# A change to a kernel

A Trainium2 kernel in raw Bass. Each change is traced through the code before it is run; then its result is given, and at the end why.

## The inputs

From the reference program:

~~~python
kernel_name = 'mk_cond_resid_d2_seqx_r4_4a3a72'
~~~

The reference program's inputs, by name, type and shape:

~~~text
x: float32 [32, 64, 512]
cond_2048: float32 [32, 512]
L0_cond_W_ih: float32 [512, 1536]
L0_cond_W_hh: float32 [512, 1536]
L0_cond_b_ih: float32 [1536]
L0_cond_b_hh: float32 [1536]
L1_cond_rms_weight: float32 [512]
L1_cond_Wk: float32 [512, 512]
L1_cond_Wo: float32 [512, 512]
L1_cond_ln_gamma: float32 [512]
L1_cond_ln_beta: float32 [512]
~~~

## The kernel

This version passes the check below. Parts that the changes do not touch are left out, as marked.

~~~python
from contextlib import ExitStack
import concourse.bass as bass
from concourse import mybir
F32 = mybir.dt.float32
F32R = mybir.dt.float32r
ALU = mybir.AluOpType
ACT = mybir.ActivationFunctionType
AX = mybir.AxisListType
B, T, D = 32, 64, 512
P = 128
NJ = D // P
G3 = 3 * P
Q = P // B
NQ = T // Q
S = 8
NB = T // S
C = 16
DVE_SHARE = 6
DVE_SQUARES = ((S, S + DVE_SHARE), (0, DVE_SHARE))
EPS = 1e-6
def gru_block_attention(nc, x_rec_d, x_t_d, cond_d, w_ih_d, w_hh_d, b_ih_d, b_hh_d, rms_d, wk_t_d, wo_t_d, gamma_d,
                        beta_d, out):
    ctx = ExitStack()
    with ctx:
        def sb(name, shape, dt=F32):
            return ctx.enter_context(nc.sbuf_tensor(name, shape, dt))
        def pb(name):
            return ctx.enter_context(nc.psum_tensor(name, [P, 512], F32))
        def sem(name):
            return ctx.enter_context(nc.semaphore(name))
# ... lines 31 to 34 left out
        wo_t = sb("wo_t", [P, NJ, D])
        b_in = sb("b_in", [P, 3 * D])
        ident = sb("ident", [P, P])
        same_b = sb("same_b", [P, P])
# ... lines 39 to 43 left out
        half = sb("half", [P, 2])
        bhh_n = sb("bhh_n", [P, P])
        x_t = sb("x_t", [P, NJ, P])
        xt_hi = sb("xt_hi", [P, NJ, P], F32R)
        xt_lo = sb("xt_lo", [P, NJ, P], F32R)
        gi_tok = sb("gi_tok", [P, 2, G3])
        gi = sb("gi", [P, 2, Q * G3])
        hist = sb("hist", [P, S, P])
        h_t = sb("h_t", [P, P])
# ... lines 53 to 55 left out
        x1 = sb("x1", [P, Q, P])
        sums = sb("sums", [P, Q])
        keys_sq, keys_wq = sb("keys_sq", [P, D]), sb("keys_wq", [P, D])
        bs = sb("bs", [P, 2, P])
        h_sum = sb("h_sum", [P, P])
        br_cur, br_turned = sb("br_cur", [P, P]), sb("br_turned", [P, P])
        xb_all = sb("xb_all", [P, T, P])
        cx_all = sb("cx_all", [P, T, P])
        br_all = sb("br_all", [P, NB * P])
        br_t = sb("br_t", [P, NJ, NB * B])
        scalar_warm = sb("scalar_warm", [P, 1])
        wo_sum = sb("wo_sum", [P, NJ])
        key_ss, key_dot = sb("key_ss", [P, 2]), sb("key_dot", [P, 2])
        key_rms, score = sb("key_rms", [P, 2]), sb("score", [P, 2])
        score_n = sb("score_n", [P, 2, NJ])
        bias_rows = xb_all[0:2 * NJ, 48:52, :].rearrange("p t u -> p (t u)")
        q_row, q_row_rec = keys_sq[:], keys_wq[:, 0:P]
        end = w_hh[:].rearrange("p k n -> p (k n)")
        att_w = end[:, 0:7 * P].rearrange("p (n u) -> p n u", u=P)
        att_first, att_t = (end[:, c * P:(c + 1) * P] for c in range(7, 9))
        cp = end[:, 10 * P:11 * P]
        squares = end[:, 11 * P:27 * P].rearrange("p (t u) -> p t u", u=P)
        dve_squares = end[:, 27 * P:39 * P].rearrange("p (t u) -> p t u", u=P)
        sumsq, var, dev, rstd, fix = (end[:, 39 * P + c * T:39 * P + (c + 1) * T] for c in range(5))
        small = end[:, 39 * P + 5 * T:]
        last_key = small[:, 0:2]
        last_var, last_rms, neg_max, prob_sum, top_max, denom = (small[:, c:c + 1] for c in range(2, 8))
        top = small[:, 8:10]
        share = small[:, 10:12]
        probs = small[:, 16:16 + NB - 1]
        w_stage = xb_all[:, 0:48, :].rearrange("p t u -> p (t u)").rearrange("p (k n) -> p k n", k=NJ)
        x_t_first = cx_all[:, 0:NJ, :]
        pick = cx_all[0:2 * NJ, 2 * NJ:3 * NJ, :]
        own_rows = cx_all[0:2 * NJ, 3 * NJ + 1, :]
        zeros = cx_all[:, 3 * NJ, :]
        bias_rec = cx_all[:, 4 * NJ:5 * NJ, :].rearrange("p t u -> p (t u)")
        gates_ps, keys_ps = pb("gates_ps"), pb("keys_ps")
        gi_ps = [pb("gi_ps0"), pb("gi_ps1")]
        small_ps, third_ps, fourth_ps = pb("small_ps"), pb("third_ps"), pb("fourth_ps")
        bias_ps = [gates_ps, gi_ps[0], gi_ps[1], small_ps]
        first_ps = [pb("first_ps"), keys_ps, third_ps, fourth_ps]
        w_ih_in = [sem(f"w_ih_in{k}") for k in range(NJ)]
        w_hh_in = [sem(f"w_hh_in{k}") for k in range(NJ)]
        bias_in, consts_in, wk_in, wo_in, h0_in, x_first_in = (
            sem("bias_in"), sem("consts_in"), sem("wk_in"), sem("wo_in"), sem("h0_in"), sem("x_first_in"))
        x_t_ready = sem("x_t_ready")
        x_res_ready = sem("x_res_ready")
        gi_moved = [sem("gi_moved0"), sem("gi_moved1")]
        warmed, bias_spread, bias_laid, bias_kept = sem("warmed"), sem("bias_spread"), sem("bias_laid"), sem("bias_kept")
        first_seeded, pe_warmed, zeros_made = sem("first_seeded"), sem("pe_warmed"), sem("zeros_made")
        bias_made, made, pick_made = sem("bias_made"), sem("made"), sem("pick_made")
        w_hi_ready, w_lo_ready = sem("w_hi_ready"), sem("w_lo_ready")
        b_in_ready, wq_ready = sem("b_in_ready"), sem("wq_ready")
        x_hi_ready, x_lo_ready = sem("x_hi_ready"), sem("x_lo_ready")
        gi_done, gi_tok_ready = sem("gi_done"), sem("gi_tok_ready")
        gates_ready, ht_ready = sem("gates_ready"), sem("ht_ready")
        seeded = sem("seeded")
        n_pre_ready = [sem("n_pre_ready0"), sem("n_pre_ready1")]
        rz_ready, n_ready = sem("rz_ready"), sem("n_ready")
        rh_ready = sem("rh_ready")
        terms_ready = sem("terms_ready")
        h_ready = sem("h_ready")
        x1_ready, sums_ready, mean_ready, cx_ready = (
            sem("x1_ready"), sem("sums_ready"), sem("mean_ready"), sem("cx_ready"))
# ... lines 120 to 139 left out
        def wait(eng, s, value):
            if not (isinstance(value, int) and value <= 0):
                eng.wait_ge(s, value)
        def chunk(w, k, j):
            return w[:, k, :].rearrange("p (g j u) -> p j g u", g=3, j=NJ)[:, j]
        def gi_cols(j):
            return slice(j * G3, (j + 1) * G3)
        def gates_bank(t):
            return first_ps[t] if isinstance(t, int) and t < Q else gates_ps
        def over_steps(row, steps=Q):
            return row[:, None, :].broadcast_to([P, steps, P])
        u_ps = {2: [gates_ps, third_ps], 3: [gi_ps[0], gi_ps[1], keys_ps, fourth_ps]}
        def u_of(c, t):
            if c == 3 or c == 2 and t < S:
                return u_ps[c][t // Q][:, (t % Q) * P:(t % Q + 1) * P]
            return cx_all[:, c * C + t, :]
        def u_count(c, t):
            if c == 0:
                return u_dve, t // Q + 1
            if c == 3 or c == 2 and t < S:
                return u_pe, (c - 2) * 2 + t // Q + 1
            return u_pool, c + t // S
        block = ctx.enter_context(nc.Block())
        @block.sync
        def _(sp):
            def move_gi(i, s):
                idx, pos = i * S + s + 5, s + 5
                q, j = i * 2 + pos // Q, pos % Q
                slot, tok = (pos // Q) % 2, pos % 2
                wait(sp, gi_tok_ready, idx + 1 - Q)
                if j == 0 and not (isinstance(q, int) and q < 3):
                    wait(sp, x1_ready, q - 1)
                sp.dma_start(gi[j * B:(j + 1) * B, slot, :], gi_tok[:, tok, :]).then_inc(gi_moved[tok], 16)
            def load_ahead(quad):
                wait(sp, x_lo_ready, quad - 1)
                sp.dma_start(x_t[:], x_t_d[:, bass.ds(quad * NJ, NJ), :]).then_inc(x_t_ready, 16)
            def load_residual(quad):
                wait(sp, xb_ready, quad)
                wait(sp, cx_ready, quad)
                wait(sp, bs_ready, quad)
                sp.dma_start(x1[:], x_rec_d[:, bass.ds(quad * Q, Q), :]).then_inc(x_res_ready, 16)
            def steps(i, first=False, last=False):
                for s in range(S):
                    if first and s == 3:
                        sp.dma_start(wo_t[:], wo_t_d.rearrange("(k p) n -> p k n", p=P)).then_inc(wo_in, 16)
                    if first and s == 7:
                        sp.dma_start(wk_t[:], wk_t_d.rearrange("(k p) n -> p k n", p=P)).then_inc(wk_in, 16)
                    if s % Q == 0 and not last:
                        load_ahead(i * 2 + s // Q + 2)
                    if s % Q == 2:
                        load_residual(i * 2 + s // Q)
                    if not (last and i * S + s + 5 >= T):
                        move_gi(i, s)
            def load_w_ih(k):
                sp.dma_start(w_stage[:, k, :], w_ih_d[k * P:(k + 1) * P, :]).then_inc(w_ih_in[k], 16)
            def load_w_hh(k):
                sp.dma_start(w_hh[:, k, :], w_hh_d[k * P:(k + 1) * P, :]).then_inc(w_hh_in[k], 16)
            sp.wait_ge(bias_made, 1)
            sp.dma_start(bias_rows[0:NJ, 0:G3], b_ih_d).then_inc(bias_in, 16)
            sp.dma_start(bias_rows[NJ:2 * NJ, P:], b_hh_d).then_inc(bias_in, 16)
            sp.dma_start(x_t_first, x_t_d[:, 0:NJ, :]).then_inc(x_first_in, 16)
            load_w_ih(0)
            sp.dma_start(hist[:, S - 1, :], cond_d).then_inc(h0_in, 16)
            load_w_ih(1)
            load_w_ih(2)
            sp.wait_ge(w_ih_in[0], 16)
            load_w_ih(3)
            load_ahead(1)
            sp.wait_ge(w_ih_in[1], 16)
            load_w_hh(0)
            sp.wait_ge(w_ih_in[2], 16)
            load_w_hh(1)
            sp.wait_ge(w_ih_in[3], 16)
            load_w_hh(2)
            load_w_hh(3)
            move_gi(0, -1)
            steps(0, first=True)
            with sp.Fori(1, NB - 1) as i:
                steps(i)
            steps(NB - 1, last=True)
            def store(first, end_):
                sp.dma_start(out[:, first:end_, :], cx_all[:, first:end_, :]).then_inc(out_stored, 16)
            for c in range(NB - 1):
                wait(sp, out_pool, c + 1)
                store(c * S, (c + 1) * S)
            for c in range(2):
                wait(sp, out_dve, c + 1)
                store(T - S + c * Q, T - S + (c + 1) * Q)
            sp.wait_ge(out_stored, 16 * (NB + 1))
        @block.gpsimd
        def _(pool):
            pool.memset(bias_rows, 0.0).then_inc(bias_made, 1)
            pool.memset(pick, 0.0).then_inc(pick_made, 1)
            pool.memset(own_rows, 0.0).then_inc(pick_made, 1)
            own = own_rows.rearrange("p (j b) -> p j b", j=NJ)
            for half_ in range(2):
                pool.wait_ge(pick_made, 2 + 2 * half_)
                pool.affine_select(out=own, in_=own, compare_op=ALU.not_equal, fill=1.0, base=-NJ * half_,
                                   pattern=[[-1, NJ], [0, B]], channel_multiplier=1).then_inc(pick_made, 1)
                pool.affine_select(out=pick, in_=pick, compare_op=ALU.not_equal, fill=1.0, base=-NJ * half_,
                                   pattern=[[-1, NJ], [0, P]], channel_multiplier=1).then_inc(pick_made, 1)
            pool.memset(ident[:], 0.0).then_inc(made, 1)
            pool.memset(same_b[:], 0.0).then_inc(made, 1)
            pool.memset(own_n[:], 0.0).then_inc(made, 1)
            pool.memset(half[:], -0.5).then_inc(made, 1)
            pool.memset(key_ss[:], 0.0).then_inc(made, 1)
            pool.memset(key_dot[:], 0.0).then_inc(made, 1)
            pool.wait_ge(made, 6)
            pool.affine_select(out=ident[:], in_=ident[:], compare_op=ALU.not_equal, fill=1.0, base=0,
                               pattern=[[-1, P]], channel_multiplier=1).then_inc(made, 1)
            for g in range(NJ):
                rows = slice(g * B, (g + 1) * B)
                v = same_b[rows, :].rearrange("p (j b) -> p j b", j=NJ)
                pool.wait_ge(made, 7 + 2 * g)
                pool.affine_select(out=v, in_=v, compare_op=ALU.not_equal, fill=1.0, base=0,
                                   pattern=[[0, NJ], [-1, B]], channel_multiplier=1).then_inc(made, 1)
                pool.wait_ge(made, 8 + 2 * g)
                pool.memset(own_n[rows, g:g + 1], 1.0).then_inc(made, 1)
            def quad_work(quad):
                wait(pool, x1_ready, quad + 1)
                pool.tensor_tensor(xb_all[:, bass.ds(quad * Q, Q), :], x1[:], over_steps(beta),
                                   ALU.add).then_inc(xb_ready, 1)
            def save_block(nb):
                wait(pool, turned_ready, nb + 1)
                pool.tensor_copy(br_all[:, bass.ds(nb * P, P)], br_cur[:])
                pool.tensor_copy(br_t[:, :, bass.ds(nb * B, B)],
                                 br_turned[:].rearrange("p (k b) -> p k b", k=NJ)).then_inc(br_saved, 1)
            pool.wait_ge(w_hh_in[NJ - 1], 16)
            for tile, chunks in ((gamma[:], gamma_d.rearrange("(j u) -> j u", j=NJ)),
                                 (beta[:], beta_d.rearrange("(j u) -> j u", j=NJ)),
                                 (wq_rec[:], rms_d.rearrange("(j u) -> j u", j=NJ)),
                                 (q_row_rec, cond_d.rearrange("(j b) u -> j b u", j=NJ)[:, 1, :])):
                pool.dma_start(tile, chunks[:, None, :].broadcast_to([NJ, B, P])).then_inc(consts_in, 16)
            pool.dma_start(q_row.rearrange("p (j u) -> p j u", j=NJ),
                           cond_d.rearrange("(j b) u -> b j u", j=NJ)[1:2].broadcast_to([P, NJ, P])
                           ).then_inc(consts_in, 16)
            pool.dma_start(wq[:], rms_d[None, :].broadcast_to([P, D])).then_inc(consts_in, 16)
            pool.wait_ge(consts_in, 16 * 6)
            quad_work(0)
            with pool.Fori(1, NB) as i:
                quad_work(i * 2 - 1)
                save_block(i - 1)
                quad_work(i * 2)
# ... lines 283 to 288 left out
            for c in (2, 3, 5):
                v = cx_all[:, c * S:(c + 1) * S, :]
                pool.tensor_tensor(v, v, over_steps(cp, S), ALU.add).then_inc(u_pool, 1)
            for c in range(NB - 1):
                pool.wait_ge(scaled, c + 1)
                v = cx_all[:, c * S:(c + 1) * S, :]
                pool.tensor_tensor(v, v, xb_all[:, c * S:(c + 1) * S, :], ALU.add).then_inc(out_pool, 1)
        @block.scalar
        def _(act):
            def split_x(quad):
                wait(act, x_t_ready, quad * 16)
                wait(act, gi_done, (quad - 1) * Q)
                act.activation(xt_hi[:], x_t[:], ACT.Copy).then_inc(x_hi_ready, 1)
            act.wait_ge(zeros_made, 1)
            act.activation(scalar_warm[:], zeros[:, 0:1], ACT.Sigmoid).then_inc(warmed, 1)
            act.wait_ge(bias_laid, 1)
            act.activation(bias_rec, first_ps[0][:], ACT.Copy).then_inc(bias_kept, 1)
            act.wait_ge(bias_kept, 1)
            act.activation(bhh_n[:], bias_rec[:, 3 * P:], ACT.Copy)
            act.wait_ge(pe_warmed, Q)
            for t in (1, 3):
                act.activation(first_ps[t][:], bias_rec, ACT.Copy).then_inc(first_seeded, 1)
            for k in range(NJ):
                act.wait_ge(w_ih_in[k], 16)
                act.activation(w_ih_hi[:, k, :], w_stage[:, k, :], ACT.Copy).then_inc(w_hi_ready, 1)
            split_x(1)
            for j in range(NJ):
                act.wait_ge(bias_spread, j + 1)
                act.activation(b_in[:, gi_cols(j)], bias_ps[j][:, 0:G3], ACT.Copy).then_inc(b_in_ready, 1)
            def seed_n():
                act.activation(gates_ps[:, 3 * P:], bhh_n[:], ACT.Copy).then_inc(seeded, 1)
            def seed_rz(i, s, t):
                if s % Q == 0:
                    for tok in range(2):
                        wait(act, gi_moved[tok], (i * 2 + s // Q) * 32)
                first = (s % Q) * G3
                act.activation(gates_ps[:, P:3 * P], gi[:, (s // Q) % 2, first + P:first + G3], ACT.Copy
                               ).then_inc(seeded, 1)
            def square_keys(group):
                rows = slice(0, (4 - group) * B)
                act.wait_ge(keys_ready, group + 1)
                act.activation(keys_sq[rows, :], gi_ps[group][rows, :], ACT.Square,
                               accum_out=key_ss[rows, group:group + 1]).then_inc(key_sq_ready, 1)
            def sum_wo(first):
                act.wait_ge(wo_in, 16)
                for k in (first, first + 1):
                    ins = act.activation(wo_t[:, k, :], wo_t[:, k, :], ACT.Copy, accum_out=wo_sum[:, k:k + 1])
                ins.then_inc(wo_summed, 1)
            def centre_wo(first):
                if first == 0:
                    act.wait_ge(wo_summed, 2)
                    act.activation(wo_sum[:], wo_sum[:], ACT.Copy, scale=-1.0 / D).then_inc(wo_summed, 1)
                act.wait_ge(wo_summed, 3)
                for k in (first, first + 1):
                    ins = act.activation(wo_t[:, k, :], wo_t[:, k, :], ACT.Identity, bias=wo_sum[:, k:k + 1])
                ins.then_inc(wo_centred, 1)
            def step(i, s, last=False):
                t = i * S + s
                wait(act, gates_ready, t + 1)
                act.activation(rz[:], gates_bank(t)[:, P:3 * P], ACT.Sigmoid).then_inc(rz_ready, 1)
                seeds = not (last and s == S - 1) and not (isinstance(t, int) and t < Q - 1)
                if seeds:
                    wait(act, rh_ready, t + 1)
                    seed_n()
                for number, c in enumerate((slice(0, B), slice(B, P))):
                    wait(act, n_pre_ready[number], t + 1)
                    act.activation(n[:, c], n[:, c], ACT.Tanh).then_inc(n_ready, 1)
                if seeds:
                    seed_rz(i, s + 1, t + 1)
                if s % Q == 2 and not last:
                    split_x(i * 2 + s // Q + 2)
                if last and s < 2:
                    sum_wo(2 * s)
                if last and s in (2, 3):
                    centre_wo(2 * (s - 2))
                if last and s in (4, 6):
                    square_keys(s // 2 - 2)
# ... lines 366 to 370 left out
            for s in range(S):
                step(NB - 1, s, last=True)
            act.wait_ge(max_ready, 1)
            act.activation(probs, fourth_ps[:, 0:NB - 1], ACT.Exp, bias=neg_max[:, 0:1],
# ... lines 375 to 385 left out
            act.wait_ge(share_ready, 1)
            act.activation(scalar_warm[:], prob_sum, ACT.Sqrt).then_inc(warmed, 1)
            def square(c, first, end_):
                for t in range(first, end_):
                    if t == first or t % Q == 0:
                        act.wait_ge(*u_count(c, t))
                    if c and t == first:
                        act.wait_ge(act_squared, c)
                    ins = act.activation(squares[:, t, :], u_of(c, t), ACT.Square,
                                         accum_out=sumsq[:, c * C + t:c * C + t + 1])
                if end_ == C:
                    ins.then_inc(act_squared, 1)
            def deviation(c):
                act.wait_ge(var_ready, c + 1)
                act.activation(dev[:, c * C:(c + 1) * C], var[:, c * C:(c + 1) * C], ACT.Sqrt).then_inc(dev_ready, 1)
            def divide(c, first, end_):
                act.wait_ge(refine_step, 5 * c + 5)
                for t in range(first, end_):
                    ins = act.activation(cx_all[:, c * C + t, :], u_of(c, t), ACT.Identity,
                                         scale=rstd[:, c * C + t:c * C + t + 1])
                    if t % Q == Q - 1:
                        ins.then_inc(act_scaled, 1)
# ... lines 408 to 423 left out
        def _(pe):
            def gi_chunk(idx, pos, quad):
                tok, j = pos % 2, pos % Q
                if j == 0:
                    wait(pe, x_lo_ready, quad)
                wait(pe, gi_tok_ready, idx - 1 - Q)
                for k in range(NJ):
                    for a, w in ((xt_hi, w_ih_hi), (xt_hi, w_ih_lo), (xt_lo, w_ih_hi)):
                        mm = pe.matmul(gi_ps[tok][:, 0:G3], a[:, k, :], w[:, k, gi_cols(j)],
                                       start=(k == 0 and a is xt_hi and w is w_ih_hi),
                                       stop=(k == NJ - 1 and a is xt_lo))
                mm.then_inc(gi_done, 1)
            def keys(group, part):
                if part == 0:
                    pe.wait_ge(gi_tok_ready, T - 1 - Q + group)
                    pe.wait_ge(wk_in, 16)
                    pe.wait_ge(br_saved, (4, NB - 1)[group])
                rows = slice(0, (4 - group) * B)
                for k in range(part * 2, part * 2 + 2):
                    mm = pe.matmul(gi_ps[group][rows, :], br_t[:, k, group * P:group * P + (4 - group) * B],
                                   wk_t[:, k, :], start=(k == 0), stop=(k == NJ - 1))
                if part == 1:
                    mm.then_inc(keys_ready, 1)
            def quad_mean(quad):
                wait(pe, sums_ready, quad + 1)
                wait(pe, cx_ready, quad)
                pe.matmul(small_ps[:, 0:Q], same_b[:], sums[:], start=True, stop=True).then_inc(mean_ready, 1)
            def step(i, s, first=False, last=False):
                t = i * S + s
                if not (isinstance(t, int) and t < Q):
                    wait(pe, seeded, t * 2 + 2 - 2 * Q)
                for k in range(NJ):
                    if k < 3:
                        wait(pe, ht_ready, t * 3 + k + 1)
                    if first and s == 0:
                        pe.wait_ge(w_hh_in[k], 16)
                    for j in range(NJ):
                        mm = pe.matmul(gates_bank(t)[j * B:(j + 1) * B, P:], h_t[:, k * B:(k + 1) * B],
                                       chunk(w_hh, k, j), start=False, stop=(k == NJ - 1), skip_group_check=True)
                mm.then_inc(gates_ready, 1)
                if not (last and t + 5 >= T):
                    gi_chunk(t + 5, s + 5, i * 2 + (s + 5) // Q)
                if last and 3 <= s < S - 1:
                    keys((s - 3) // 2, (s - 3) % 2)
                if s % Q == 0 and not (first and s == 0):
                    quad_mean(i * 2 + s // Q - 1)
            pe.wait_ge(zeros_made, 2)
            for t in (1, 3, 2, 0):
                pe.matmul(first_ps[t][:], xt_hi[:, 0, :], xt_hi[:], start=True, stop=True).then_inc(pe_warmed, 1)
            pe.wait_ge(pick_made, 6)
            pe.wait_ge(bias_in, 32)
            pe.matmul(first_ps[0][:], own_rows, bias_rows, start=True, stop=True).then_inc(bias_laid, 1)
            pe.wait_ge(x_first_in, 16)
            for k in range(NJ):
                pe.wait_ge(w_ih_in[k], 16)
                for t in range(Q):
                    if k == 0 and t == 0:
                        pe.wait_ge(bias_kept, 1)
                    if k == 0 and t == 1:
                        pe.wait_ge(first_seeded, Q - 1)
                    for j in range(NJ):
                        pe.matmul(first_ps[t][j * B:(j + 1) * B, 0:G3], x_t_first[:, k, t::Q],
                                  w_stage[:, k, gi_cols(j)], start=False, stop=False, skip_group_check=True)
            for j in range(NJ):
                pe.matmul(bias_ps[j][:], pick[:, j, :], bias_rows, start=True, stop=True).then_inc(bias_spread, 1)
            pe.wait_ge(made, 6 + 1 + 2 * NJ)
            pe.wait_ge(b_in_ready, NJ)
            gi_chunk(Q, Q, 1)
            for s in range(S):
                step(0, s, first=True)
            with pe.Fori(1, NB - 1) as i:
                for s in range(S):
                    step(i, s)
            for s in range(S):
                step(NB - 1, s, last=True)
            pe.wait_ge(score_ready, 1)
            pe.matmul(fourth_ps[:, 0:NB], same_b[:], score_n[:].rearrange("p h n -> p (h n)"),
                      start=True, stop=True).then_inc(scores_ps_ready, 1)
            def recurrence_layout(dst, stationary, w, ks=range(NJ)):
                for k in ks:
                    for j in range(NJ):
                        mm = pe.matmul(dst[j * B:(j + 1) * B, 0:P], stationary[:, k * B:(k + 1) * B],
                                       w[:, k, j * P:(j + 1) * P], start=(k == 0), stop=(k == NJ - 1))
                return mm
            for _ in range(12):
                pe.matmul(third_ps[:, 0:G3], xt_hi[:, 0, :], w_ih_hi[:, 0, 0:G3], start=True, stop=True)
            pe.wait_ge(turned_ready, NB)
            recurrence_layout(keys_ps, br_turned, wk_t).then_inc(last_keys_ready, 1)
            pe.wait_ge(wo_centred, 2)
            recurrence_layout(gates_ps, br_turned, wo_t, (0, 1))
            quad_mean(NQ - 1)
            pe.wait_ge(last_dot_ready, 1)
            pe.wait_ge(last_sq_ready, 1)
            pe.matmul(third_ps[:, 0:2], same_b[:], last_key, start=True, stop=True).then_inc(last_sums_ready, 1)
            recurrence_layout(gates_ps, br_turned, wo_t, (2, 3)).then_inc(last_proj_ready, 1)
            pe.wait_ge(att_t_ready, 1)
            recurrence_layout(gi_ps[0], att_t, wo_t).then_inc(first_proj_ready, 1)
            def add_cp(c, number):
                bank, first_step = u_ps[c][number], c * C + number * Q
                pe.matmul(bank[:], ident[:], cx_all[:, first_step:first_step + Q, :], start=True, stop=False)
                pe.matmul(bank[:], ident[:], over_steps(cp), start=False, stop=True).then_inc(u_pe, 1)
            def spread_var(c):
                pe.wait_ge(act_squared, c + 1)
                if c < 2:
                    pe.wait_ge(dve_squared, (c + 1) * DVE_SHARE)
                wait(pe, var_ready, c)
                pe.matmul(small_ps[:, c * C:(c + 1) * C], same_b[:], sumsq[:, c * C:(c + 1) * C], start=True, stop=True
                          ).then_inc(var_summed, 1)
            pe.wait_ge(cx_ready, NQ)
# ... lines 533 to 543 left out
        def _(dve):
            def split_x(quad):
                wait(dve, x_hi_ready, quad)
                dve.tensor_tensor(xt_lo[:], x_t[:], xt_hi[:].bitcast(F32), ALU.subtract).then_inc(x_lo_ready, 1)
            def keep_gi(idx, pos):
                tok, j = pos % 2, pos % Q
                wait(dve, gi_done, idx + 1 - Q)
                wait(dve, gi_moved[tok], (idx - tok - Q) * 8)
                dve.tensor_tensor(gi_tok[:, tok, :], gi_ps[tok][:, 0:G3], b_in[:, gi_cols(j)],
                                  ALU.add).then_inc(gi_tok_ready, 1)
            parts = (slice(0, B), slice(B, 2 * B), slice(2 * B, P))
            first, rest = parts[0], slice(B, P)
            def take_n(number):
                c = parts[number]
                dve.scalar_tensor_tensor(out=n[:, c], in0=z[:, c], scalar=1.0, in1=n[:, c],
                                         op0=ALU.subtract, op1=ALU.mult).then_inc(terms_ready, 1)
            def add_terms(t, s, number):
                wait(dve, terms_ready, t * 5 + 3 + number)
                c = parts[number]
                dve.tensor_tensor(hist[:, s, c], zh[:, c], n[:, c], ALU.subtract).then_inc(h_ready, 1)
            def turn_state(t, s, number):
                wait(dve, h_ready, t * 3 + 1 + number)
                c = parts[number]
                dve.transpose(h_t[:, c], hist[:, s, c]).then_inc(ht_ready, 1)
            def quad_sum(slot, quad):
                wait(dve, x_res_ready, (quad + 1) * 16)
                wait(dve, xb_ready, quad)
                wait(dve, h_ready, quad * (3 * Q) + 3 * Q)
                dve.tensor_tensor(x1[:], hist[:, Q * slot:Q * slot + Q, :], x1[:], ALU.add
                                  ).then_inc(x1_ready, 1)
            def quad_partial_sums(quad):
                wait(dve, x1_ready, quad + 1)
                dve.tensor_reduce(sums[:], x1[:], AX.X, ALU.add).then_inc(sums_ready, 1)
            def quad_centre(quad):
                wait(dve, mean_ready, quad + 1)
                dve.scalar_tensor_tensor(out=cx_all[:, bass.ds(quad * Q, Q), :],
                                         in0=small_ps[:, 0:Q, None].broadcast_to([P, Q, P]),
                                         scalar=-1.0 / D, in1=x1[:], op0=ALU.mult, op1=ALU.add
                                         ).then_inc(cx_ready, 1)
            def quad_steps_sum(slot):
                dve.tensor_reduce(bs[:, slot, :], x1[:].rearrange("p t u -> p u t"), AX.X, ALU.add
                                  ).then_inc(bs_ready, 1)
            def block_sum(nb):
                wait(dve, bs_ready, nb * 2 + 2)
                dve.tensor_tensor(br_cur[:], bs[:, 0, :], bs[:, 1, :], ALU.add).then_inc(br_ready, 1)
                wait(dve, br_ready, nb + 1)
                dve.transpose(br_turned[:], br_cur[:]).then_inc(turned_ready, 1)
            def keys_dot(group):
                rows = slice(0, (4 - group) * B)
                dve.wait_ge(key_sq_ready, group + 1)
                wait(dve, key_dot_ready, group)
                dve.tensor_tensor_reduce(keys_wq[rows, :], gi_ps[group][rows, :], wq[rows, :], 1.0, 0.0, ALU.mult,
                                         ALU.add, key_dot[rows, group:group + 1]).then_inc(key_dot_ready, 1)
            def sum_ahead():
                dve.wait_ge(x_res_ready, NQ * 16)
                dve.tensor_reduce(bs[:, 1, :], x1[:].rearrange("p t u -> p u t"), AX.X, ALU.add).then_inc(pre_step, 1)
                dve.wait_ge(h_ready, 3 * T - 3)
                dve.tensor_reduce(h_sum[:], hist[:, Q:S - 1, :].rearrange("p t u -> p u t"), AX.X, ALU.add
                                  ).then_inc(pre_step, 1)
                keys_dot(1)
                dve.wait_ge(pre_step, 2)
                dve.tensor_tensor(bs[:, 1, :], bs[:, 1, :], h_sum[:], ALU.add).then_inc(pre_step, 1)
                dve.tensor_scalar(key_ss[:], key_ss[:], 1.0 / D, EPS, ALU.mult, ALU.add).then_inc(key_var_ready, 1)
                dve.wait_ge(pre_step, 3)
                dve.tensor_tensor(bs[:, 1, :], bs[:, 1, :], bs[:, 0, :], ALU.add).then_inc(pre_step, 1)
                dve.wait_ge(br_saved, NB - 1)
                dve.wait_ge(pre_step, 4)
            def score_keys():
                dve.wait_ge(key_rms_ready, 1)
                dve.wait_ge(key_dot_ready, 2)
                dve.tensor_tensor(score[:], key_dot[:], key_rms[:], ALU.mult).then_inc(key_dot_ready, 1)
                dve.wait_ge(key_dot_ready, 3)
                dve.tensor_tensor(score_n[:], score[:, :, None].broadcast_to([P, 2, NJ]),
                                  own_n[:, None, :].broadcast_to([P, 2, NJ]), ALU.mult).then_inc(score_ready, 1)
            def step(i, s, peeled=False, last=False):
                t = i * S + s
                slot, tt = s // Q, s % Q
                quad = i * 2 + slot
                wait(dve, rz_ready, t + 1)
                bank = gates_bank(t)
                i_n = bank[:, 0:P] if bank is not gates_ps else gi[:, slot, tt * G3:tt * G3 + P]
                dve.tensor_tensor(r, bank[:, 3 * P:], r, ALU.mult).then_inc(rh_ready, 1)
                before = hist[:, (s - 1) % S, :]
                dve.tensor_tensor(zh[:, first], z[:, first], before[:, first], ALU.mult).then_inc(terms_ready, 1)
                wait(dve, rh_ready, t + 1)
                for number, c in enumerate((first, rest)):
                    dve.tensor_tensor(n[:, c], r[:, c], i_n[:, c], ALU.add).then_inc(n_pre_ready[number], 1)
                dve.tensor_tensor(zh[:, rest], z[:, rest], before[:, rest], ALU.mult).then_inc(terms_ready, 1)
                turned = not (last and s == S - 1)
                wait(dve, n_ready, t * 2 + 1)
                take_n(0)
                add_terms(t, s, 0)
                if turned:
                    turn_state(t, s, 0)
                wait(dve, n_ready, t * 2 + 2)
                take_n(1)
                take_n(2)
                add_terms(t, s, 1)
                add_terms(t, s, 2)
                if not turned:
                    return
                turn_state(t, s, 1)
                turn_state(t, s, 2)
                if not (last and t + 5 >= T):
                    keep_gi(t + 5, s + 5)
                if tt == 2 and not last:
                    split_x(quad + 2)
                if peeled and s < 3:
                    return
                done = (s + 1) // Q - 1
                dslot, dquad = done % 2, i * 2 + done
                if (s + 1) % Q == 0:
                    quad_sum(dslot, dquad)
                    quad_partial_sums(dquad)
                if (s + 1) % Q == 1:
                    quad_centre(dquad)
                if (s + 1) % Q == 2:
                    quad_steps_sum(dslot)
                if (s + 1) % Q == 3 and dslot == 1:
                    block_sum(i - 1)
                if last and s == 4:
                    keys_dot(0)
                if last and s == 6:
                    sum_ahead()
                    score_keys()
            def split_w(k):
                dve.wait_ge(w_hi_ready, k + 1)
                dve.tensor_tensor(w_ih_lo[:, k, :], w_stage[:, k, :], w_ih_hi[:, k, :].bitcast(F32),
                                  ALU.subtract).then_inc(w_lo_ready, 1)
            dve.memset(zeros, 0.0).then_inc(zeros_made, 1)
            dve.wait_ge(zeros_made, 1)
            dve.tensor_copy(xt_hi[:], zeros[:, None, :].broadcast_to([P, NJ, P])).then_inc(zeros_made, 1)
            dve.wait_ge(bias_kept, 1)
            dve.wait_ge(pe_warmed, Q)
            dve.tensor_copy(first_ps[2][:], bias_rec).then_inc(first_seeded, 1)
            dve.wait_ge(h0_in, 16)
            for c in parts:
                dve.transpose(h_t[:, c], hist[:, S - 1, c]).then_inc(ht_ready, 1)
            for k in range(NJ):
                split_w(k)
            split_x(1)
            dve.wait_ge(b_in_ready, NJ)
            keep_gi(Q, Q)
            for s in range(S):
                step(0, s, peeled=True)
                if s == 6:
                    dve.wait_ge(consts_in, 16 * 6)
                    dve.tensor_tensor(wq[:], wq[:], q_row, ALU.mult).then_inc(wq_ready, 1)
                    dve.tensor_tensor(wq_rec[:], wq_rec[:], q_row_rec, ALU.mult).then_inc(wq_ready, 1)
            with dve.Fori(1, NB - 1) as i:
                for s in range(S):
                    step(i, s)
            for s in range(S):
                step(NB - 1, s, last=True)
            dve.wait_ge(h_ready, 3 * T)
            dve.tensor_tensor(br_cur[:], bs[:, 1, :], hist[:, S - 1, :], ALU.add).then_inc(br_ready, 1)
            dve.wait_ge(br_ready, NB)
            dve.transpose(br_turned[:], br_cur[:]).then_inc(turned_ready, 1)
            dve.wait_ge(scores_ps_ready, 1)
            dve.tensor_reduce(top[:, 0:1], fourth_ps[:, 0:NB - 1], AX.X, ALU.max).then_inc(top_step, 1)
            dve.tensor_reduce(neg_max, fourth_ps[:, 0:NB - 1], AX.X, ALU.max, negate=True).then_inc(max_ready, 1)
            quad_sum(1, NQ - 1)
            dve.wait_ge(probs_ready, 1)
            dve.tensor_tensor(att_w, br_all[:, 0:(NB - 1) * P].rearrange("p (n u) -> p n u", u=P),
                              probs[:, :, None].broadcast_to([P, NB - 1, P]), ALU.mult).then_inc(att_step, 1)
            dve.wait_ge(wq_ready, 2)
            dve.wait_ge(last_keys_ready, 1)
            dve.tensor_tensor_reduce(keys_wq[:, 0:P], keys_ps[:, 0:P], wq_rec[:], 1.0, 0.0, ALU.mult, ALU.add,
                                     last_key[:, 1:2]).then_inc(last_dot_ready, 1)
            dve.wait_ge(att_step, 1)
            dve.tensor_reduce(att_first, att_w.rearrange("p n u -> p u n"), AX.X, ALU.add).then_inc(att_step, 1)
            dve.wait_ge(last_sums_ready, 1)
            dve.tensor_scalar(last_var, third_ps[:, 0:1], 1.0 / D, EPS, ALU.mult, ALU.add
                              ).then_inc(last_var_ready, 1)
            dve.wait_ge(att_step, 2)
# ... lines 719 to 724 left out
            dve.wait_ge(top_step, 3)
            dve.tensor_scalar(top, top, top_max[:, 0:1], None, ALU.subtract).then_inc(top_step, 1)
            dve.wait_ge(share_ready, 1)
            dve.wait_ge(last_proj_ready, 1)
            dve.tensor_scalar(cp, gates_ps[:, 0:P], share[:, 1:2], None, ALU.mult).then_inc(cp_step, 1)
            dve.scalar_tensor_tensor(out=denom, in0=prob_sum, scalar=share[:, 0:1], in1=share[:, 1:2],
                                     op0=ALU.mult, op1=ALU.add).then_inc(denom_step, 1)
            dve.wait_ge(first_proj_ready, 1)
            dve.wait_ge(cp_step, 1)
            dve.scalar_tensor_tensor(out=cp, in0=gi_ps[0][:, 0:P], scalar=share[:, 0:1], in1=cp,
                                     op0=ALU.mult, op1=ALU.add).then_inc(cp_step, 1)
            dve.wait_ge(denom_step, 1)
            dve.reciprocal(denom, denom).then_inc(denom_step, 1)
            dve.wait_ge(cp_step, 2)
            dve.wait_ge(denom_step, 2)
            dve.tensor_scalar(cp, cp, denom[:, 0:1], None, ALU.mult).then_inc(cp_ready, 1)
            def dve_square(c, first, end_):
                dve.wait_ge(*u_count(c, end_ - 1))
                for t in range(first, end_):
                    dve.tensor_tensor_reduce(dve_squares[:, c * DVE_SHARE + t - DVE_SQUARES[c][0], :], u_of(c, t),
                                             u_of(c, t), 1.0, 0.0, ALU.mult, ALU.add,
                                             sumsq[:, c * C + t:c * C + t + 1]).then_inc(dve_squared, 1)
            def refine(c, part):
                steps = slice(c * C, (c + 1) * C)
                v, r, f = var[:, steps], rstd[:, steps], fix[:, steps]
                if part == 0:
                    dve.wait_ge(var_summed, c + 1)
                    dve.tensor_scalar(v, small_ps[:, steps], 1.0 / D, EPS, ALU.mult, ALU.add).then_inc(var_ready, 1)
                    return
                if part == 1:
# ... lines 755 to 781 left out
            def times_gamma(first_step, number):
                dve.wait_ge(act_scaled, number)
                v = cx_all[:, first_step:first_step + Q, :]
                return dve.tensor_tensor(v, v, over_steps(gamma), ALU.mult)
            def add_cp(first):
                v = cx_all[:, first:first + Q, :]
                dve.tensor_tensor(v, v, over_steps(cp), ALU.add).then_inc(u_dve, 1)
            dve.wait_ge(cp_ready, 1)
            for first in range(0, C, Q):
# ... lines 791 to 808 left out
            for number, first_step in enumerate((T - S, T - Q)):
# ... lines 810 to 812 left out
                dve.wait_ge(scaled, NB + number)
                dve.tensor_tensor(v, v, xb_all[:, steps, :], ALU.add).then_inc(out_dve, 1)
def kernel(**inputs):
    import numpy as _np
# ... lines 817 to 821 left out
    def by_chunk(a, gates):
        return a.reshape(-1, 3, NJ, P)[:, list(gates)].transpose(0, 2, 1, 3)
# ... lines 824 to 837 left out
    for name, a in laid_out.items():
        a = _np.ascontiguousarray(a)
        arrays[f"in_{name}_dram"] = a
        args.append(nc.dram_tensor(f"in_{name}_dram", a.shape, _mybir.dt.from_np(a.dtype), kind="ExternalInput").ap())
    args.append(nc.dram_tensor("out_dram", (P, T, P), F32, kind="ExternalOutput").ap())
# ... lines 843 to 847 left out
~~~

## The check

Each version is built for the chip and then run in the instruction-level simulator with its race detector on. The run must end, and the outputs must be finite and agree with the reference within bounds. A version can fail by a data race, a semaphore race, a deadlock, NaN or inf, wrong values, a read of memory that it has not written, or a refusal by the build. The simulator fills memory that was never written with NaN and refuses most reads of bytes that still belong to an earlier tile.

## Change 1, to the kernel above

~~~diff
--- before.py
+++ after.py
@@ -68,7 +68,7 @@
         key_ss, key_dot = sb("key_ss", [P, 2]), sb("key_dot", [P, 2])
         key_rms, score = sb("key_rms", [P, 2]), sb("score", [P, 2])
         score_n = sb("score_n", [P, 2, NJ])
-        bias_rows = xb_all[0:2 * NJ, 48:52, :].rearrange("p t u -> p (t u)")
+        bias_rows = xb_all[:, 48:52, :].rearrange("p t u -> p (t u)")
         q_row, q_row_rec = keys_sq[:], keys_wq[:, 0:P]
         end = w_hh[:].rearrange("p k n -> p (k n)")
         att_w = end[:, 0:7 * P].rearrange("p (n u) -> p n u", u=P)
@@ -85,14 +85,13 @@
         probs = small[:, 16:16 + NB - 1]
         w_stage = xb_all[:, 0:48, :].rearrange("p t u -> p (t u)").rearrange("p (k n) -> p k n", k=NJ)
         x_t_first = cx_all[:, 0:NJ, :]
-        pick = cx_all[0:2 * NJ, 2 * NJ:3 * NJ, :]
-        own_rows = cx_all[0:2 * NJ, 3 * NJ + 1, :]
+        own_rows = cx_all[:, 3 * NJ + 1, :]
+        b_hh_rz = cx_all[:, 5 * NJ:7 * NJ, :].rearrange("p (j c) u -> p j (c u)", j=NJ)
         zeros = cx_all[:, 3 * NJ, :]
         bias_rec = cx_all[:, 4 * NJ:5 * NJ, :].rearrange("p t u -> p (t u)")
         gates_ps, keys_ps = pb("gates_ps"), pb("keys_ps")
         gi_ps = [pb("gi_ps0"), pb("gi_ps1")]
         small_ps, third_ps, fourth_ps = pb("small_ps"), pb("third_ps"), pb("fourth_ps")
-        bias_ps = [gates_ps, gi_ps[0], gi_ps[1], small_ps]
         first_ps = [pb("first_ps"), keys_ps, third_ps, fourth_ps]
         w_ih_in = [sem(f"w_ih_in{k}") for k in range(NJ)]
         w_hh_in = [sem(f"w_hh_in{k}") for k in range(NJ)]
@@ -101,7 +100,8 @@
         x_t_ready = sem("x_t_ready")
         x_res_ready = sem("x_res_ready")
         gi_moved = [sem("gi_moved0"), sem("gi_moved1")]
-        warmed, bias_spread, bias_laid, bias_kept = sem("warmed"), sem("bias_spread"), sem("bias_laid"), sem("bias_kept")
+        warmed, bias_laid, bias_kept = sem("warmed"), sem("bias_laid"), sem("bias_kept")
+        b_in_loaded = sem("b_in_loaded")
         first_seeded, pe_warmed, zeros_made = sem("first_seeded"), sem("pe_warmed"), sem("zeros_made")
         bias_made, made, pick_made = sem("bias_made"), sem("made"), sem("pick_made")
         w_hi_ready, w_lo_ready = sem("w_hi_ready"), sem("w_lo_ready")
@@ -212,6 +212,10 @@
             sp.wait_ge(w_ih_in[3], 16)
             load_w_hh(2)
             load_w_hh(3)
+            sp.wait_ge(w_hh_in[1], 16)
+            sp.dma_start(b_in[:], b_ih_d.rearrange("j n -> (j n)")[None, :].broadcast_to([P, 3 * D])
+                         ).then_inc(b_in_loaded, 16)
+            sp.dma_start(b_hh_rz, b_hh_d[None, :, 0:2 * P].broadcast_to([P, NJ, 2 * P])).then_inc(b_in_loaded, 16)
             move_gi(0, -1)
             steps(0, first=True)
             with sp.Fori(1, NB - 1) as i:
@@ -228,16 +232,12 @@
             sp.wait_ge(out_stored, 16 * (NB + 1))
         @block.gpsimd
         def _(pool):
-            pool.memset(bias_rows, 0.0).then_inc(bias_made, 1)
-            pool.memset(pick, 0.0).then_inc(pick_made, 1)
             pool.memset(own_rows, 0.0).then_inc(pick_made, 1)
             own = own_rows.rearrange("p (j b) -> p j b", j=NJ)
             for half_ in range(2):
-                pool.wait_ge(pick_made, 2 + 2 * half_)
+                pool.wait_ge(pick_made, 1 + half_)
                 pool.affine_select(out=own, in_=own, compare_op=ALU.not_equal, fill=1.0, base=-NJ * half_,
                                    pattern=[[-1, NJ], [0, B]], channel_multiplier=1).then_inc(pick_made, 1)
-                pool.affine_select(out=pick, in_=pick, compare_op=ALU.not_equal, fill=1.0, base=-NJ * half_,
-                                   pattern=[[-1, NJ], [0, P]], channel_multiplier=1).then_inc(pick_made, 1)
             pool.memset(ident[:], 0.0).then_inc(made, 1)
             pool.memset(same_b[:], 0.0).then_inc(made, 1)
             pool.memset(own_n[:], 0.0).then_inc(made, 1)
@@ -264,6 +264,9 @@
                 pool.tensor_copy(br_all[:, bass.ds(nb * P, P)], br_cur[:])
                 pool.tensor_copy(br_t[:, :, bass.ds(nb * B, B)],
                                  br_turned[:].rearrange("p (k b) -> p k b", k=NJ)).then_inc(br_saved, 1)
+            pool.wait_ge(b_in_loaded, 32)
+            rz_cols = b_in[:].rearrange("p (j n) -> p j n", j=NJ)[:, :, P:]
+            pool.tensor_tensor(rz_cols, rz_cols, b_hh_rz, ALU.add).then_inc(b_in_ready, 1)
             pool.wait_ge(w_hh_in[NJ - 1], 16)
             for tile, chunks in ((gamma[:], gamma_d.rearrange("(j u) -> j u", j=NJ)),
                                  (beta[:], beta_d.rearrange("(j u) -> j u", j=NJ)),
@@ -304,17 +307,15 @@
             act.wait_ge(bias_laid, 1)
             act.activation(bias_rec, first_ps[0][:], ACT.Copy).then_inc(bias_kept, 1)
             act.wait_ge(bias_kept, 1)
-            act.activation(bhh_n[:], bias_rec[:, 3 * P:], ACT.Copy)
             act.wait_ge(pe_warmed, Q)
             for t in (1, 3):
                 act.activation(first_ps[t][:], bias_rec, ACT.Copy).then_inc(first_seeded, 1)
             for k in range(NJ):
                 act.wait_ge(w_ih_in[k], 16)
                 act.activation(w_ih_hi[:, k, :], w_stage[:, k, :], ACT.Copy).then_inc(w_hi_ready, 1)
+            act.wait_ge(pe_warmed, Q + 1)
             split_x(1)
-            for j in range(NJ):
-                act.wait_ge(bias_spread, j + 1)
-                act.activation(b_in[:, gi_cols(j)], bias_ps[j][:, 0:G3], ACT.Copy).then_inc(b_in_ready, 1)
+            act.activation(bhh_n[:], bias_rec[:, 3 * P:], ACT.Copy)
             def seed_n():
                 act.activation(gates_ps[:, 3 * P:], bhh_n[:], ACT.Copy).then_inc(seeded, 1)
             def seed_rz(i, s, t):
@@ -470,9 +471,15 @@
             pe.wait_ge(zeros_made, 2)
             for t in (1, 3, 2, 0):
                 pe.matmul(first_ps[t][:], xt_hi[:, 0, :], xt_hi[:], start=True, stop=True).then_inc(pe_warmed, 1)
-            pe.wait_ge(pick_made, 6)
+            def keep_warm(times):
+                for _ in range(times):
+                    mm = pe.matmul(gates_ps[:], xt_hi[:, 0, :], xt_hi[:], start=True, stop=True)
+                return mm
+            keep_warm(2)
+            pe.wait_ge(pick_made, 3)
             pe.wait_ge(bias_in, 32)
             pe.matmul(first_ps[0][:], own_rows, bias_rows, start=True, stop=True).then_inc(bias_laid, 1)
+            keep_warm(6).then_inc(pe_warmed, 1)
             pe.wait_ge(x_first_in, 16)
             for k in range(NJ):
                 pe.wait_ge(w_ih_in[k], 16)
@@ -484,10 +491,7 @@
                     for j in range(NJ):
                         pe.matmul(first_ps[t][j * B:(j + 1) * B, 0:G3], x_t_first[:, k, t::Q],
                                   w_stage[:, k, gi_cols(j)], start=False, stop=False, skip_group_check=True)
-            for j in range(NJ):
-                pe.matmul(bias_ps[j][:], pick[:, j, :], bias_rows, start=True, stop=True).then_inc(bias_spread, 1)
             pe.wait_ge(made, 6 + 1 + 2 * NJ)
-            pe.wait_ge(b_in_ready, NJ)
             gi_chunk(Q, Q, 1)
             for s in range(S):
                 step(0, s, first=True)
@@ -644,6 +648,9 @@
                     return
                 turn_state(t, s, 1)
                 turn_state(t, s, 2)
+                if peeled and s == 0:
+                    dve.wait_ge(b_in_ready, 1)
+                    keep_gi(Q, Q)
                 if not (last and t + 5 >= T):
                     keep_gi(t + 5, s + 5)
                 if tt == 2 and not last:
@@ -671,6 +678,7 @@
                 dve.tensor_tensor(w_ih_lo[:, k, :], w_stage[:, k, :], w_ih_hi[:, k, :].bitcast(F32),
                                   ALU.subtract).then_inc(w_lo_ready, 1)
             dve.memset(zeros, 0.0).then_inc(zeros_made, 1)
+            dve.memset(bias_rows, 0.0).then_inc(bias_made, 1)
             dve.wait_ge(zeros_made, 1)
             dve.tensor_copy(xt_hi[:], zeros[:, None, :].broadcast_to([P, NJ, P])).then_inc(zeros_made, 1)
             dve.wait_ge(bias_kept, 1)
@@ -682,8 +690,6 @@
             for k in range(NJ):
                 split_w(k)
             split_x(1)
-            dve.wait_ge(b_in_ready, NJ)
-            keep_gi(Q, Q)
             for s in range(S):
                 step(0, s, peeled=True)
                 if s == 6:
~~~

### Trace

1. Hunks in order.
- `bias_rows` grows from 8 to 128 partitions of `xb_all[:, 48:52, :]`.
- `pick` goes; `own_rows` grows to 128 partitions; new `b_hh_rz` = `cx_all[:, 20:28, :]` viewed [P, 4, 256]; `bias_ps` goes.
- `bias_spread` is replaced by `b_in_loaded`.
- SP: two broadcast DMAs, into `b_in` and `b_hh_rz`, after `w_hh_in[1]`.
- Pool: `bias_rows` and `pick` memsets go, `pick_made` counts change.
- Pool: a new add into the r/z columns of `b_in`, incrementing `b_in_ready` once.
- ACT: the `bhh_n` copy moves after `split_x(1)`; new `pe_warmed >= 5` wait; `b_in` copies go.
- PE: `keep_warm` matmuls into `gates_ps`; `pick_made >= 3`.
- PE: spread matmuls and the `b_in_ready` wait go.
- DVE: `keep_gi(Q, Q)` moves into step 0.
- DVE: memset of `bias_rows`, incrementing `bias_made`.
- DVE: old `keep_gi(Q, Q)` and its wait go.

2. Selector and bias matmul. `pick_made`: memset gives 1; half 0 waits 1, gives 2; half 1 waits 2, gives 3; PE waits 3. The selects fill 1.0 where p - 4·half - j = 0, so rows 0..7 only; rows 8..127 stay 0. `bias_rows` is zeroed on all 128 partitions by DVE. SP's `wait_ge(bias_made, 1)` precedes both loads, and PE's `bias_in >= 32` follows them. The K=128 matmul adds 0·0 for the extra rows, so `first_ps[0]` is unchanged. The memset (steps 48..51) does not overlap `w_stage` (0..47) or `zeros` (`cx_all` step 12).

3. Value of `b_in`. The old contents for chunk j were row j plus row 4+j of `bias_rows`, columns 0:384. Row j holds `b_ih_d[j]` at 0:384; row 4+j holds `b_hh_d[j]` at 128:512. So columns 128:384 got `b_hh_d[j, 0:256]`. The new version loads `b_ih_d` flat as [P, 1536] and adds `b_hh_rz` to `[:, :, P:]`, shape [P, 4, 256] on both sides: the same sum. All operands are SBUF, legal for GpSimd. `wait_ge(b_in_loaded, 32)` is the full count of both DMAs. DVE's first read waits `b_in_ready >= 1`.

4. `b_hh_rz` bytes. Steps 20..27 do not overlap `x_t_first` (0..3), `zeros` (12), `own_rows` (13) or `bias_rec` (16..19). The next writer is `quad_centre(5)` on DVE, far behind DVE's `b_in_ready` wait, which covers Pool's read.

5. Cycles? SP issues both DMAs before `move_gi(0, -1)`, which waits `gi_tok_ready >= 1`. That increment is now in DVE step 0. It needs `rz_ready` (ACT), `gates_ready` (PE step 0: `ht_ready` 1..3, `w_hh_in`), `gi_done >= 1` and `b_in_ready`. PE's `gi_chunk(4, 4, 1)` waits `x_lo_ready >= 1`, and its `gi_tok_ready` value is -1, skipped. `gi_chunk(5)` value 0 is skipped; `gi_chunk(6)` waits 1, in PE step 1, and DVE supplies `ht_ready` 4..6 before `keep_gi`. ACT's `pe_warmed >= 5` needs `keep_warm(6)`, which follows `bias_laid` with no further wait. `keep_gi(5)` waits `gi_moved[1] >= 0`, skipped. Nothing waits on itself.

6. `xt_hi`. `keep_warm` reads it; ACT's `split_x(1)` overwrites it behind `act.wait_ge(pe_warmed, Q + 1)`. The fifth increment sits on the last matmul, and the Trainium skill ("TensorE: Matmul & The Clock Gate") states that matmuls finish in program order. That line closes it.

7. `gates_ps` bits. `keep_warm` uses `start=True` over all 128 partitions and 512 columns, writing zeros; it sets every bit, as the old `bias_ps[0]` matmul did. ACT's seeds at t=3 come after `pe_warmed >= 5`, and step 4's `start=False` matmuls accumulate onto them. `gi_ps` and `small_ps` users start their own groups.

8. `bhh_n`. The copy reads `bias_rec`, behind the retained `bias_kept` wait. First reader is `seed_n` at t=3 on ACT. The copy carries no increment. Is it covered? The sigmoid of step 0 follows it and increments `rz_ready`; `seed_n` waits `rh_ready >= 4`, which DVE gives after `rz_ready >= 4`. The ACT queue is strict FIFO, so the chain through later ACT completions covers it. `bias_rec` is first overwritten by `quad_centre(4)`.

9. Waits removed with the blocks: `bias_spread` on ACT, `b_in_ready >= NJ` on PE and on DVE. What else did they order? In the old code the spread matmuls came after the `first_ps` input matmuls. ACT's increments of `b_in_ready` also followed its `w_ih_hi` copies and `split_x(1)`.
- `w_ih_hi`, `w_ih_lo`: PE waits `x_lo_ready >= 1`, incremented after all four `split_w`, which waited `w_hi_ready`. Covered.
- `w_stage` and `x_t_first` overwritten by `quad_work(0)` and `quad_centre(0)`: behind `x1_ready`, after step 3 and `gates_ready`.
- `first_ps[0]`: ACT reads it, PE then waits `bias_kept >= 1`. Kept.
- `first_ps[1..3]`: PE waits `first_seeded >= 3`. Kept.
- `gates_ps`, `gi_ps`, `small_ps`: no ACT read remains before the loop, so PE needs no wait.

10. `gi_ps[0]` and `gi_tok` after the move. PE writes `gi_ps[0]` at idx 4, DVE reads it after `gi_done >= 1`. PE's rewrite at idx 6 waits `gi_tok_ready >= 1`, the increment of that read. `gi_tok_ready` increments keep the order idx 4, 5, 6, and idx 67 is never reached, the last being 63. `keep_gi(6)` waits `gi_moved[0] >= 16`, the DMA of `move_gi(0, -1)`. During `keep_gi(4)` PE may write `gi_ps[1]` or `first_ps[1]`, different banks.

11. `split_x(2)`, ACT step 2: waits `gi_done >= 4`, so idx 4..7 have read `xt_hi`; idx 7 waits `gi_tok_ready >= 2`, given in DVE step 0. Satisfiable.

12. Neighbours on DVE. `memset(bias_rows)` lies between `memset(zeros)` and `wait_ge(zeros_made, 1)`, on different bytes. `keep_gi(4)` has one PSUM and one SBUF input, both from partition 0. On Pool, the new add follows `memset(own_n...)`, on unrelated bytes; `made` still reaches 15 before the `b_in_loaded` stall. The `consts_in` DMAs only come later, and DVE needs them at s == 6.

13. Space shrinks by nothing and grows by nothing; the semaphore count is unchanged. The shapes of `b_ih_d` and `b_hh_d` are laid out in the left-out part of `kernel`; the printed loads imply [4, 384] each. Both broadcasts have 128 partitions outermost and contiguous runs of 6144 and 1024 bytes. They are issued from SP without a cast.

14. Weighing. No fault is certain on any schedule. The riskiest new access is `keep_warm` reading `xt_hi` against ACT's overwrite, closed by `act.wait_ge(pe_warmed, Q + 1)`; next is `b_in`, closed by `b_in_loaded >= 32` and `b_in_ready >= 1`. The remaining exposure is the unsignalled `bhh_n` copy and the builder's view of the broadcast DMAs. The version should pass.

Verdict before the run: it passes the check (chance of passing: 85 in 100).

### Result

The version failed with a data race.

~~~text
RaceCondition: Serialization hazard (Pool instruction with Q7 core 0 writing SBUF partitions 96-111 then Pool instruction with Q7 core 6 writing SBUF partitions 96-111): the earlier instruction is Pool instruction #23 and engine Pool is only synchronized with Pool instructions through #22 when the current instruction issues; two Q7 cores both reading, or both writing, the same 16 SBUF partitions at the same time can corrupt data and hang the Pool engine (seen on trn2 hardware). Make the Pool engine wait for the earlier instruction's completion before it issues the current one.
Earlier instruction:
I-267 :  PL Memset wait:S[made]>=14 out=[dt.float32@own_n_set+387:[[4, 32], [1, 1]]] mode=Const constant=1065353216  update:S[made]++1
Current instruction:
I-269 :  PL TensorTensor wait:S[b_in_loaded]>=32 out=[dt.float32@b_in_set+128:[[1536, 128], [384, 4], [1, 256]]] in=[dt.float32@b_in_set+128:[[1536, 128], [384, 4], [1, 256]], dt.float32@cx_all_set+2560:[[8192, 128], [1, 1024]]] op=AluOpType.add  update:S[b_in_ready]++1
~~~

## Trying a fix

The message pairs Pool's last `pool.memset(own_n[rows, g:g + 1], 1.0)` with the change's new `pool.tensor_tensor(rz_cols, rz_cols, b_hh_rz, ALU.add)`. At g = 3 the memset starts at partition 96, so its Q7 core 0 writes partitions 96-111. The add starts at partition 0, where core 6 writes them. Disjoint tensors do not help. The memset waits `made >= 14` and brings `made` to 15, which Pool never awaits; `b_in_loaded >= 32` orders only SP's loads. The added add set the fault off. Pool has to await 15 = 6 + 1 + 2 * NJ before it. A wait directly before the add is enough, since the loop already waits between its own shifted operations. The other printed Pool compute operations start at partition 0.

~~~diff
--- before.py
+++ after.py
@@ -265,4 +265,5 @@
                 pool.tensor_copy(br_t[:, :, bass.ds(nb * B, B)],
                                  br_turned[:].rearrange("p (k b) -> p k b", k=NJ)).then_inc(br_saved, 1)
+            pool.wait_ge(made, 6 + 1 + 2 * NJ)
             pool.wait_ge(b_in_loaded, 32)
             rz_cols = b_in[:].rearrange("p (j n) -> p j n", j=NJ)[:, :, P:]
~~~

The last `own_n` memset itself raises `made` to 15, so the wait proves that its cores have finished before the add issues. It cannot deadlock: all 15 increments come from earlier Pool instructions. No semaphore or memory is added, and PE already awaits the same count. The remaining risk is a second fault that this one hid, around the moved `keep_gi`, the uncounted `bhh_n` copy or the broadcast loads; their printed waits appear complete. Chance of passing: 88 in 100.

The patched version passed the check.

The run confirms that the added wait clears the reported hazard and that no second fault shows in the check; it was not run on a chip. The patch cures the fault: it supplies the missing completion wait and keeps the whole change. It gives up only an overlap of the last `own_n` memset with the new add, which is the fault itself. The printed Pool code shows no other place to mend.

## Why change 1 failed

On Pool, two Q7 cores must not both write, or both read, the same 16 partitions at once, whatever bytes they touch. That rule comes from the message; the Trainium skill ("GPSIMD Engine Reference") adds that consecutive Pool instructions do not order the cores.

Before the change, only waits and `dma_start` calls lay between the memset and the next Pool compute. That compute, in `quad_work(0)`, stood behind `x1_ready >= 1`, which DVE raises only after PE steps that follow `pe.wait_ge(made, 6 + 1 + 2 * NJ)`.

The message reports corruption and hangs on trn2; an overlap needs the memset still in flight when both loads land, which was not run on a chip.

The trace in hindsight. Step 12 visited the exact pair and closed it wrongly: "the new add follows `memset(own_n...)`, on unrelated bytes". It took disjoint bytes and program order as enough on Pool, and read "`made` still reaches 15 before the `b_in_loaded` stall" as completion, though an increment that is only issued earlier has not necessarily arrived.

The printed code showed the habit: in the `g` loop, `pool.wait_ge(made, 7 + 2 * g)` and `pool.wait_ge(made, 8 + 2 * g)` separate each partition-sliced instruction from its neighbour, although `same_b` and `own_n` are different tensors. The add was the first to break that chain. Step 14 then ranked `xt_hi` and `b_in`, left the pair out and wrongly concluded that the version should pass.

Step 13 holds, and it says itself that the host layout is left out. The unsignalled `bhh_n` copy, which step 14 named as exposure, stands unchanged in the patched version and was not the fault.

To carry over. When a Pool compute instruction is inserted among others, compare the start partitions of its operands with those of the Pool compute instructions that may still be in flight. Where different starts make two different cores both read, or both write, the same 16 partitions, check that Pool's waits prove that the earlier instruction has finished, even if the two touch different tensors. A wait on another queue's DMA semaphore does not by itself supply that order.
